# A change to a kernel

A Trainium2 kernel in raw Bass. Each change is traced through the code before it is run; then its result is given, and at the end why.

## The inputs

The reference program's inputs, by name, type and shape:

~~~text
L0_attn_a_inputs_q: float32 [8, 512, 256]
L0_attn_a_Wq: float32 [256, 256]
L0_attn_a_bq: float32 [256]
L0_attn_a_Wk: float32 [256, 256]
L0_attn_a_bk: float32 [256]
L0_attn_a_Wv: float32 [256, 256]
L0_attn_a_bv: float32 [256]
L0_attn_a_Wo: float32 [256, 256]
L0_attn_a_bo: float32 [256]
L0_attn_b_in_proj_w: float32 [1024, 256]
L0_attn_b_conv_w: float32 [512, 512, 4]
L0_attn_b_conv_b: float32 [512]
L0_attn_b_dt_w: float32 [512, 512]
L0_attn_b_dt_b: float32 [512]
L0_attn_b_A_log: float32 [512, 16]
L0_attn_b_D: float32 [512]
L0_attn_b_B_w: float32 [16, 512]
L0_attn_b_C_w: float32 [16, 512]
L0_attn_b_out_w: float32 [256, 512]
L0_ffn_Wr: float32 [256, 8]
L0_ffn_br: float32 [8]
L0_ffn_W1: float32 [8, 256, 512]
L0_ffn_b1: float32 [8, 512]
L0_ffn_W2: float32 [8, 512, 256]
L0_ffn_b2: float32 [8, 256]
~~~

## The kernel

This version passes the check below. Parts that the changes do not touch are left out, as marked.

~~~python
from contextlib import ExitStack
import concourse.bass as bass
from concourse import mybir
P = 128
BATCH, SEQ, D = 8, 512, 256
TOK = BATCH * SEQ
NCH = TOK // P
CPB = SEQ // P
KD = D // P
HEAD = 16
HPT = P // HEAD
E, HID = 8, 512
KH = HID // P
DI, NS, TAPS = 512, 16, 4
KI = DI // P
TILES = NCH + E - 1
TURNS = TILES // 2
XB = 8
XT = XB // 2
PAD = TAPS - 1
# ... lines 21 to 23 left out
I32 = mybir.dt.int32
U32 = mybir.dt.uint32
ALU = mybir.AluOpType
ACT = mybir.ActivationFunctionType
AX = mybir.AxisListType
ds = bass.DynSlice
RC, RA, AHEAD = 2, 5, 3
SLOTS = NS * KI
PAIRS, PE_PAIRS = NS // 2, 3
# ... lines 33 to 54 left out
CLIP_AT = (36, 44, 50, 56)
WT_AT = (39, 46, 52, 58)
BTC_AT = 41
GATE_AT = (45, 51, 57, 60)
# ... lines 59 to 73 stand in the diff
        def S(name):
            if name not in sems:
                sems[name] = ctx.enter_context(nc.semaphore(name))
# ... lines 77 to 85 stand in the diff
        ident = cst[:, C_ID:C_ID + P]
        tri, ones = cst[:, C_TRI:C_TRI + P], cst[:, C_ONE:C_ONE + P]
        blk = cst[:, C_BLK:C_BLK + P]
        heads = cst[:, C_BLK:C_BLK + P].rearrange("p (h m) -> p h m", h=HPT)[:, :, 0]
        tapw = sb("tapw", [P, TAPS, KD, DI])
        zw = sb("zw", [P, KD, DI])
        dtw = sb("dtw", [P, KI, DI])
        bcw = sb("bcw", [P, KI, 2 * NS])
        outw = sb("outw", [P, KI, D])
        a_neg = sb("a_neg", [P, KI, NS])
        mvec = sb("mvec", [P, 3, KI])
        far = sb("far", [P, KI * NS])
        far_sum = sb("far_sum", [P, 1])
        far_flag = sb("far_flag", [P, 1], I32)
        m_bt = [sb(f"m_bt{i}", [P, CPB, NS]) for i in range(2)]
# ... lines 101 to 109 stand in the diff
                self.at = at
            def take(self, n):
                v = arena[:, self.at:self.at + n]
                self.at += n
                assert self.at <= AR, self.at
                return v
        fs = Space(0)
        w1 = fs.take(E * KD * HID).rearrange("p (e k h) -> p e k h", e=E, k=KD)
        w2 = fs.take(E * KH * D).rearrange("p (e k d) -> p e k d", e=E, k=KH)
        b2 = fs.take(E * D).rearrange("p (e d) -> p e d", e=E)
        FEED = fs.at
        s = Space(FEED)
# ... lines 122 to 127 left out
        a_xt = s.take(KD * SEQ).rearrange("p (k t) -> p k t", k=KD)
        a_eq = s.take(KD * SEQ).rearrange("p (k t) -> p k t", k=KD)
        a_rq = s.take(KD * SEQ).rearrange("p (k t) -> p k t", k=KD)
        a_qf = s.take(KD * SEQ).rearrange("p (k t) -> p k t", k=KD)
        a_k = s.take(CPB * D).rearrange("p (c d) -> p c d", c=CPB)
        a_ek = s.take(CPB * D).rearrange("p (c d) -> p c d", c=CPB)
        a_v = s.take(CPB * KD * (P + 1)).rearrange("p (c k n) -> p c k n", c=CPB, k=KD)
        a_kv = s.take(KD * (P + HPT)).rearrange("p (k n) -> p k n", k=KD)
# ... lines 136 to 161 stand in the diff
        m_u = [u.rearrange("p (k t) -> p k t", k=KI) for u in u_raw]
        m_xn = [u[:, 0:CPB * D].rearrange("p (c d) -> p c d", c=CPB) for u in u_raw]
        m_dt = [s.take(KI * SEQ).rearrange("p (k t) -> p k t", k=KI) for _ in range(2)]
        m_sz = s.take(KI * SEQ).rearrange("p (k t) -> p k t", k=KI)
        m_xt = [s.take(KD * (SEQ + PAD)).rearrange("p (k t) -> p k t", k=KD) for _ in range(2)]
        m_wt = [s.take(CPB * DI).rearrange("p (c d) -> p c d", c=CPB) for _ in range(2)]
        m_dbt = [s.take(CPB * DI).rearrange("p (c d) -> p c d", c=CPB) for _ in range(2)]
        m_a = [s.take(SEQ) for _ in range(RA)]
        m_he = [s.take(KI * SEQ).rearrange("p (k t) -> p k t", k=KI) for _ in range(3)]
        m_ho = [s.take(KI * SEQ).rearrange("p (k t) -> p k t", k=KI) for _ in range(2)]
# ... lines 172 to 178 stand in the diff
        def row(c):
            return ds(c, 1) if not isinstance(c, int) else slice(c, c + 1)
        def load_ffn(eng, r):
            for e in range(E):
                eng.dma_start(w1[:, e], T["W1"][e].rearrange("(k p) h -> p k h", p=P)).then_inc(S(f"ld_ffn{r}"), 16)
                eng.dma_start(w2[:, e], T["W2"][e].rearrange("(k p) d -> p k d", p=P)).then_inc(S(f"ld_ffn{r}"), 16)
            eng.dma_start(b2, T["b2"].partition_broadcast(P)).then_inc(S(f"ld_ffn{r}"), 16)
        LD_FFN = 16 * (2 * E + 1)
        @block.sync
        def _(sp):
            xin = T["x"].rearrange("b (c p) d -> p b c d", p=P)
            for b in range(BATCH):
                if b == 1:
                    sp.dma_start(cst[:, :], T["cst"]).then_inc(S("ld_cst"), 16)
# ... lines 193 to 226 stand in the diff
                sp.dma_start(x[:, b * CPB:(b + 1) * CPB, :],
                             x_mid[b * SEQ:(b + 1) * SEQ].rearrange("(c p) d -> p c d", p=P))\
                    .then_inc(S(f"ld_mid{min(b, 1)}"), 16)
            for b in range(BATCH):
                sp.wait_ge(S("m_bchi"), b + 1)
                sp.dma_start(c_rows[b % 2], m_bc[NS:2 * NS, :]).then_inc(S("m_cst"), 16)
                sp.wait_ge(S("m_cst"), 16 * (b + 1))
                for n in range(NS):
# ... lines 235 to 261 stand in the diff
                g.tensor_tensor(xv, xv, bo.unsqueeze(1).to_broadcast([P, CPB, D]), ALU.add).then_inc(S("a_bias"), 1)
            g.wait_ge(S("ld_a"), 16 * 7)
# ... lines 264 to 284 stand in the diff
                g.memset(xt[:, :, 0:PAD], 0.0).then_inc(S("m_zero"), 1)
            def c_product(i):
                h = m_ho[i // 2 % 2] if i % 2 else m_he[i // 2 % 3]
                g.wait_ge(S("m_scan"), KI * (i + 1))
                g.wait_ge(S(f"m_cl{i % RC}"), 16 * (i // RC + 1))
                g.tensor_tensor(h, h, m_c[i % RC].unsqueeze(1).to_broadcast([P, KI, SEQ]), ALU.mult)\
                    .then_inc(S("m_cp"), 1)
            for pair in range(BATCH * NS // 2):
                c_product(2 * pair)
# ... lines 294 to 300 stand in the diff
            a.dma_start(wqkv[:, :, 0:D], T["Wq"].rearrange("(k p) n -> p k n", p=P)).then_inc(S("ld_a"), 16)
            a.dma_start(wqkv[:, :, D:2 * D], T["Wk"].rearrange("(k p) n -> p k n", p=P)).then_inc(S("ld_a"), 16)
            a.dma_start(wqkv[:, :, 2 * D:3 * D], T["Wv"].rearrange("(k p) n -> p k n", p=P)).then_inc(S("ld_a"), 16)
            a.dma_start(wo, T["Wo"].rearrange("(k p) n -> p k n", p=P)).then_inc(S("ld_a"), 16)
            a.dma_start(bkv, T["bkv"].partition_broadcast(P)).then_inc(S("ld_a"), 16)
            a.dma_start(bo, T["bo"].partition_broadcast(P)).then_inc(S("ld_a"), 16)
            a.dma_start(bq, T["bq"]).then_inc(S("ld_a"), 16)
            a.dma_start(wr[:, :, :], T["Wr"].rearrange("(k p) e -> p k e", p=P)).then_inc(S("ld_r"), 16)
            a.dma_start(br[:, :], T["br"].partition_broadcast(P)).then_inc(S("ld_r"), 16)
            a.dma_start(b1t[:, :, :], T["b1"]).then_inc(S("ld_r"), 16)
            a.wait_ge(S("ld_x1"), 16 * (BATCH - 1))
            for dst, name in ((zw, "zw"), (dtw, "dtw"), (bcw, "bcw"), (outw, "outw")):
                a.dma_start(dst[:, :, :], T[name].rearrange("(k p) n -> p k n", p=P)).then_inc(S("ld_m"), 16)
            a.dma_start(a_neg[:, :, :], T["A_log"]).then_inc(S("ld_m"), 16)
            a.dma_start(mvec[:, :, :], T["mvec"]).then_inc(S("ld_m"), 16)
            def xt_copy(b):
                a.wait_ge(S("a_tr"), b + 1)
                if not (isinstance(b, int) and b == 0):
                    a.wait_ge(S("a_kvp"), CPB * b)
                for k in range(KD):
                    last = a.activation(a_xt[:, k, :], ps[k][:, :], ACT.Copy)
                last.then_inc(S("a_xt"), 1)
            def attention(b, before, more):
                a.wait_ge(S("a_q"), b + 1)
                if not (isinstance(b, int) and b == 0):
# ... lines 326 to 330 left out
                if before:
                    o_copy(b - 1)
                a.wait_ge(S("a_kb"), CPB * b + CPB)
                if not (isinstance(b, int) and b == 0):
# ... lines 335 to 338 left out
            def o_copy(b):
                a.wait_ge(S("a_otr"), b + 1)
                if not (isinstance(b, int) and b == 0):
                    a.wait_ge(S("a_ymm"), b)
                for k in range(KD):
                    last = a.activation(a_ot[:, k, :], ps[2 + k][:, :], ACT.Copy)
                last.then_inc(S("a_ot"), 1)
            a.wait_ge(S("ld_a"), 16 * 7)
            xt_copy(0)
            attention(0, False, True)
            with a.Fori(1, BATCH - 1) as b:
# ... lines 350 to 355 stand in the diff
                    if b >= 2:
                        a.wait_ge(S("f_lgmm"), BATCH * r + b - 1)
                    for k in range(KD):
                        last = a.activation(f_xt[b % 2][:, k, :], ps[2 * (b % 2) + k][:, :], ACT.Copy)
                    last.then_inc(S("f_xt"), 1)
# ... lines 361 to 371 stand in the diff
                    a.activation(a_neg[:, :, :], a_neg[:, :, :], ACT.Copy, scale=-1.0).then_inc(S("m_aexp"), 1)
                    a.activation(mvec[:, 1, :], mvec[:, 1, :], ACT.Copy, scale=0.5).then_inc(S("m_aexp"), 1)
                def xt(par, n):
                    a.wait_ge(S(f"f{r}_tr{par}"), n + 1)
                    a.wait_ge(S(f"f{r}_h{par}"), n)
                    a.activation(t_xt[par], ps[par][:, 0:KD * P].rearrange("p (k t) -> p k t", k=KD), ACT.Copy)\
# ... lines 378 to 385 left out
                def expert(j):
                    return a.value_load(tile_e[0:1, ds(j, 1)] if not isinstance(j, int) else tile_e[0:1, j:j + 1],
                                        min_val=0, max_val=E - 1)
                H = TILES // 2
                a.wait_ge(S("f_pos"), r + 1)
                xt(0, 0)
                xt(1, 0)
                def turn(i, more):
                    relu(expert(2 * i), 0, i)
                    xt(0, i + 1)
                    relu(expert(2 * i + 1), 1, i)
                    if more:
                        xt(1, i + 1)
                turn(0, True)
                with a.Fori(1, H - 1) as i:
                    turn(i, True)
# ... lines 402 to 407 stand in the diff
                    if n >= 2:
                        a.wait_ge(S("m_y0"), KI * (n - 1))
                i = CPB * n + c
                a.activation(m_xn[n % 2][:, c, :], x[:, i, :], ACT.Identity, bias=nw[2][:, i:i + 1],
                             scale=rstd[:, i:i + 1]).then_inc(S("m_xn"), 1)
            def m_xtcopy(n, k):
                a.wait_ge(S("m_xtr"), KD * n + k + 1)
                a.activation(m_xt[n % 2][:, k, PAD:], ps[XT_BANK[k]][:, :], ACT.Copy).then_inc(S("m_xtc"), 1)
# ... lines 416 to 419 left out
            def m_bchi(n):
# ... lines 421 to 423 left out
                a.activation(m_bc[0:2 * NS, :], ps[BC_BANK][0:2 * NS, :], ACT.Copy).then_inc(S("m_bchi"), 1)
            def m_utevac(n, o):
                a.wait_ge(S("m_utr"), KI * n + o + 1)
                a.activation(m_wt[n % 2][:, :, o * P:(o + 1) * P],
                             ps[UT_BANK[o]][:, :].rearrange("p (c d) -> p c d", c=CPB), ACT.Copy)\
                    .then_inc(S("m_utc"), 1)
            def m_thevac(n, o):
# ... lines 431 to 434 left out
                a.activation(dt, dt, ACT.Copy, bias=0.5, scale=0.5).then_inc(S("m_dt0"), 1)
# ... lines 436 to 448 left out
            def m_input(i, c):
                b, n = i // NS, i % NS
# ... lines 451 to 455 left out
                a.activation(m_dbt[i % 2][:, c, :], m_wt[b % 2][:, c, :], ACT.Copy, bias=1e-6,
# ... lines 457 to 496 left out
        def _(v):
            chain = S("v_chain")
            count = [0]
            def link(ins):
                count[0] += 1
                ins.then_inc(chain, 1)
                v.wait_ge(chain, count[0])
# ... lines 504 to 536 left out
            def a_kvbias(b):
                if not (isinstance(b, int) and b == 0):
                    v.wait_ge(S("a_kvmm"), b)
                for c in range(CPB):
# ... lines 541 to 543 left out
                    v.tensor_tensor(a_k[:, c, :], ps[4 + c % 2][:, 0:D], bkv[:, 0:D], ALU.add).then_inc(S("a_kb"), 1)
# ... lines 545 to 550 left out
            def a_normalise(b):
# ... lines 552 to 563 left out
                for bank, u0, n in AT_BANKS:
                    g = ps[bank][:, 0:n * (P + HPT)].rearrange("p (u n) -> p u n", u=n)
                    last = v.tensor_tensor(o[:, u0:u0 + n], g[:, :, 0:P].rearrange("p u (h m) -> p u h m", h=HPT),
                                           a_nr[:, u0 * HPT:(u0 + n) * HPT].rearrange("p (u h) -> p u h", u=n)
                                           .unsqueeze(3).to_broadcast([P, n, HPT, HEAD]), ALU.mult)
                last.then_inc(S("a_o"), 1)
            def a_qfeature(b):
                v.wait_ge(S("a_eq"), b + 1)
                if not (isinstance(b, int) and b == 0):
                    v.wait_ge(S("a_at"), b)
                v.scalar_tensor_tensor(out=a_qf, in0=a_eq, scalar=1.0, in1=a_rq, op0=ALU.min, op1=ALU.add)\
                    .then_inc(S("a_qf"), 1)
            def a_mask(b):
                v.wait_ge(S("a_kvmm"), b + 1)
                for k in range(KD):
                    g = ps[4][:, k * (P + 1):(k + 1) * (P + 1)]
                    v.tensor_tensor(a_kv[:, k, 0:P], g[:, 0:P], blk, ALU.mult)
                    last = v.tensor_scalar(a_kv[:, k, P:P + HPT], heads, g[:, P:P + 1], None, ALU.mult)
                last.then_inc(S("a_mask"), 1)
            def a_update(b):
                v.wait_ge(S("a_ymm"), b + 1)
                v.wait_ge(S("a_bias"), b + 1)
                for h in range(2):
                    c = CPB * b + 2 * h
                    xv = x[:, ds(c, 2) if not isinstance(b, int) else slice(c, c + 2), :]
                    last = v.tensor_tensor(xv, ps[6 + h][:, :].rearrange("p (c d) -> p c d", c=2), xv, ALU.add)
# ... lines 590 to 593 left out
                last.then_inc(S("a_xupd"), 1)
            def attention(b, before, more):
                if more:
                    a_norm(b + 1)
                if before:
# ... lines 599 to 602 left out
                if before:
# ... lines 604 to 608 left out
            v.wait_ge(S("ld_x1"), 16 * (BATCH - 1))
            first_stats(CPB, NCH)
            v.wait_ge(S("ld_a"), 16 * 7)
            v.wait_ge(S("ld_cst"), 16)
            v.wait_ge(S("a_vone"), 1)
            attention(0, False, True)
            with v.Fori(1, BATCH - 1) as b:
                attention(b, True, True)
# ... lines 617 to 623 stand in the diff
                for b in range(BATCH):
                    if b >= 2:
                        v.wait_ge(S("f_tr"), BATCH * r + b - 1)
                    for c in range(CPB):
                        last = ln_apply(f_xn[b % 2][:, c, :], CPB * b + c)
                    last.then_inc(S("f_xn"), 1)
# ... lines 630 to 635 left out
                v_log = ps[7][:, 0:NCH * E].rearrange(ce, e=E)
                link(v.tensor_tensor(lg, v_log, br[:, :].unsqueeze(1).to_broadcast([P, NCH, E]), ALU.add))
                link(v.tensor_reduce(r_mx, lg, AX.X, ALU.max))
                top = r_mx.unsqueeze(2).to_broadcast([P, NCH, E])
                link(v.tensor_tensor(eq, lg, top, ALU.is_equal))
                v.tensor_tensor(lg, lg, top, ALU.subtract).then_inc(S("f_lg"), 1)
                link(v.tensor_tensor(eq, eq, cst[:, C_DESC:C_DESC + E].unsqueeze(1).to_broadcast([P, NCH, E]), ALU.mult))
                link(v.tensor_reduce(r_m2, eq, AX.X, ALU.max))
                v.tensor_tensor(oh, eq, r_m2.unsqueeze(2).to_broadcast([P, NCH, E]), ALU.is_equal)\
                    .then_inc(S("f_oh"), 1)
                v.wait_ge(S("f_ex"), r + 1)
                link(v.tensor_reduce(r_se, ex, AX.X, ALU.add))
                link(v.reciprocal(r_mx, r_se))
                link(v.tensor_copy(pmax, r_mx))
                v.wait_ge(S("f_rank"), r + 1)
                link(v.tensor_copy(tot, ps[6][:, 0:NCH * E].rearrange("p (c e) -> p e c", e=E)))
                link(v.tensor_tensor_scan(out=r_cum, data0=cst[:, C_RST:C_RST + E * NCH], data1=r_tot, initial=0.0,
                                          op0=ALU.mult, op1=ALU.add))
                link(v.tensor_tensor(r_cmp.rearrange(ec, e=E), cum[:, :, NCH - 1:NCH].to_broadcast([P, E, NCH]),
                                     cst[:, C_THR:C_THR + NCH].unsqueeze(1).to_broadcast([P, E, NCH]), ALU.is_gt))
                link(v.tensor_reduce(r_tl, r_cmp.rearrange(ec, e=E), AX.X, ALU.add))
                link(v.tensor_tensor_scan(out=r_te, data0=ones[:, 0:E], data1=r_tl, initial=0.0,
                                          op0=ALU.mult, op1=ALU.add))
                v.tensor_tensor(r_ba, r_te, r_tl, ALU.subtract)
                link(v.tensor_tensor(cum, cum, tot, ALU.subtract))
                link(v.tensor_scalar(r_ba, r_ba, float(P), -1.0, ALU.mult, ALU.add))
                link(v.tensor_tensor(cum, cum, r_ba.unsqueeze(2).to_broadcast([P, E, NCH]), ALU.add))
                link(v.tensor_tensor(pm, ps[5][:, 0:NCH * E].rearrange(ce, e=E), r_cum.rearrange("p (e c) -> p c e", e=E),
# ... lines 664 to 687 stand in the diff
                    e = v.value_load(tile_e[0:1, ds(j, 1)] if not isinstance(j, int) else tile_e[0:1, j:j + 1],
                                     min_val=0, max_val=E - 1)
                    v.wait_ge(S(f"f{r}_ymm{par}"), k + 1)
                    if not (isinstance(k, int) and k == 0):
# ... lines 692 to 727 stand in the diff
                first_stats(lo, hi)
                v.scalar_tensor_tensor(out=nw[2][:, lo:hi], in0=mean[:, lo:hi], scalar=-1.0, in1=rstd[:, lo:hi],
                                       op0=ALU.mult, op1=ALU.mult).then_inc(S("m_stat0"), 1)
            m_stats(0, CPB)
            v.wait_ge(S("m_aexp"), 3)
            link(v.tensor_scalar(far[:, :], a_neg[:, :, :].rearrange("p k s -> p (k s)"), -5.0, None, ALU.is_lt))
            v.tensor_reduce(far_sum[:, :], far[:, :], AX.X, ALU.add).then_inc(S("m_far"), 1)
            v.wait_ge(S("m_farsum"), 1)
            link(v.tensor_copy(far_flag[:, :], ps[7][:, 0:1]))
# ... lines 737 to 739 left out
            def m_btcopy(n):
                v.wait_ge(S("m_btr"), n + 1)
                v.tensor_copy(m_bt[n % 2][:, :, :], ps[BT_BANK][:, :].rearrange("p (c j) -> p c j", c=CPB)[:, :, 0:NS])\
                    .then_inc(S("m_btc"), 1)
            def m_weigh(n, o):
# ... lines 745 to 747 left out
                v.tensor_tensor(w, ps[DTT_BANK[o]][:, :].rearrange("p (c d) -> p c d", c=CPB), w, ALU.mult)\
                    .then_inc(S("m_wt"), 1)
            def m_gate(b, o):
                v.wait_ge(S("m_zth"), KI * b + o + 1)
                v.scalar_tensor_tensor(out=m_sz[:, o, :], in0=m_sz[:, o, :], scalar=1.0,
                                       in1=ps[Z_BANK[o]][:, :], op0=ALU.add, op1=ALU.mult).then_inc(S("m_sz"), 1)
            def m_skip(b, k):
                v.wait_ge(S("m_nsum"), KI * (PE_PAIRS * (b + 1) - 1) + k + 1)
                v.scalar_tensor_tensor(out=ps[4 + k][:, :], in0=m_u[b % 2][:, k, :], scalar=mvec[:, 2, k:k + 1],
                                       in1=ps[4 + k][:, :], op0=ALU.mult, op1=ALU.add).then_inc(S("m_y0"), 1)
            def m_add(pair, k):
# ... lines 759 to 765 left out
                v.tensor_tensor(ps[4 + k][:, :], ps[4 + k][:, :], m_he[pair % 3][:, k, :], ALU.add)\
                    .then_inc(S("m_add"), 1)
            def m_final(b, k):
                v.wait_ge(S("m_add"), KI * ((PAIRS - PE_PAIRS) * (b + 1) - 1) + k + 1)
                v.wait_ge(S("m_sz"), KI * b + k + 1)
                v.scalar_tensor_tensor(out=m_sz[:, k, :], in0=ps[4 + k][:, :], scalar=0.5, in1=m_sz[:, k, :],
                                       op0=ALU.mult, op1=ALU.mult).then_inc(S("m_y"), 1)
            def m_update(b, h, bank):
# ... lines 774 to 776 left out
                v.tensor_tensor(xv, ps[bank][:, :].rearrange("p (c d) -> p c d", c=2), xv, ALU.add)\
                    .then_inc(S("m_xupd"), 1)
                if h == 0:
                    return
                v.wait_ge(S("m_xupd"), 2 * b + 2)
# ... lines 782 to 791 left out
            def m_scan(g, clip):
# ... lines 793 to 807 left out
                v.tensor_tensor_scan(out=h[:, k, :], data0=m_a[g % RA], data1=ps[2 + g % 2][:, :],
                                     initial=0.0, op0=ALU.mult, op1=ALU.add).then_inc(S("m_scan"), 1)
# ... lines 810 to 844 left out
        def _(t):
# ... lines 846 to 870 left out
            def a_attend(b):
                t.wait_ge(S("a_qf"), b + 1)
                t.wait_ge(S("a_mask"), b + 1)
                if not (isinstance(b, int) and b == 0):
                    t.wait_ge(S("a_xadd"), b)
                for bank, u0, n in AT_BANKS:
                    for u in range(u0, u0 + n):
                        c, k = u // KD, u % KD
                        at = (u - u0) * (P + HPT)
                        last = t.matmul(ps[bank][:, at:at + P + HPT], a_qf[:, k, c * P:(c + 1) * P], a_kv[:, k, :],
# ... lines 881 to 903 left out
            def attention(b, before, more):
                a_query(b)
                if before:
                    a_attend(b - 1)
                a_keyvalue(b)
                if before:
# ... lines 910 to 914 left out
            t.wait_ge(S("ld_cst"), 16)
# ... lines 916 to 919 left out
            with t.Fori(1, BATCH - 1) as b:
                attention(b, True, True)
            attention(BATCH - 1, True, False)
# ... lines 923 to 928 stand in the diff
                    t.wait_ge(S("a_xupd"), BATCH)
                else:
                    t.wait_ge(S("m_stat"), BATCH)
                for b in range(BATCH):
                    t.wait_ge(S("f_xn"), BATCH * r + b + 1)
                    if b >= 2:
                        t.wait_ge(S("f_xt"), BATCH * r + b - 1)
                    for k in range(KD):
                        for c in range(CPB):
                            last = turned(ps[2 * (b % 2) + k][:, c * P:(c + 1) * P], f_xn[b % 2][:, c, :], k, c)
# ... lines 939 to 941 left out
                logits(r, BATCH - 1)
                t.wait_ge(S("f_oh"), r + 1)
                t.matmul(ps[5][:, 0:NCH * E], tri, r_oh, start=True, stop=True)
# ... lines 945 to 961 stand in the diff
                        t.wait_ge(S(f"f{r}_xt{par}"), n)
                    for k in range(KD):
                        last = turned(ps[par][:, k * P:(k + 1) * P], t_n[par], k, 0)
                    last.then_inc(S(f"f{r}_tr{par}"), 1)
                def expert(j):
                    return t.value_load(tile_e[0:1, ds(j, 1)] if not isinstance(j, int) else tile_e[0:1, j:j + 1],
# ... lines 968 to 983 left out
                def second(j, par, n):
                    e = expert(j)
                    t.wait_ge(S(f"f{r}_relu{par}"), n + 1)
                    t.wait_ge(S(f"f{r}_y{par}"), n)
# ... lines 988 to 992 left out
                H = TILES // 2
                t.wait_ge(S(f"ld_ffn{r}"), LD_FFN)
                t.wait_ge(S("f_pos"), r + 1)
# ... lines 996 to 998 left out
                def turn(i, more):
                    turn_hidden(0, i)
                    first(2 * i + 1, 1, i)
                    tr(0, i + 1)
                    second(2 * i, 0, i)
                    turn_hidden(1, i)
                    first(2 * i + 2, 0, i + 1)
                    if more:
                        tr(1, i + 1)
                    second(2 * i + 1, 1, i)
                turn(0, True)
                with t.Fori(1, H - 1) as i:
                    turn(i, True)
                turn(H - 1, False)
                turn_hidden(0, H)
                second(TILES - 1, 0, H)
            def logits(r, b):
                t.wait_ge(S("f_xt"), BATCH * r + b + 1)
                for c in range(CPB):
                    j = (CPB * b + c) * E
                    for k in range(KD):
                        last = t.matmul(ps[7][:, j:j + E], f_xt[b % 2][:, k, c * P:(c + 1) * P], wr[:, k, :],
# ... lines 1021 to 1026 stand in the diff
                    if n:
                        t.wait_ge(S("m_wt"), KI * n)
                elif n >= 2:
                    t.wait_ge(S("m_sz"), KI * (n - 1))
# ... lines 1031 to 1033 left out
            def m_conv(n, o, i):
                if o == 0 and i == 0:
                    t.wait_ge(S("m_xtc"), KD * n + 1)
                if o == 0 and i == TAPS:
# ... lines 1038 to 1040 left out
                d, k = i // TAPS, i % TAPS
                mm = t.matmul(ps[CONV_BANK[o]][:, :], tapw[:, k, d, o * P:(o + 1) * P], m_xt[n % 2][:, d, k:k + SEQ],
                              start=(i == 0), stop=(i == TAPS * KD - 1))
                if i == TAPS * KD - 1:
# ... lines 1045 to 1050 left out
            def m_bcmm(n, k):
                if k == 0:
                    t.wait_ge(S("m_utc"), KI * (n + 1))
                mm = t.matmul(ps[BC_BANK][0:2 * NS, :], bcw[:, k, :], m_u[n % 2][:, k, :], start=(k == 0), stop=(k == KI - 1))
                if k == KI - 1:
                    mm.then_inc(S("m_bcmm"), 1)
            def m_dtmm(n, o, k):
                if k == 0:
                    if o == 0 and n >= 2:
                        t.wait_ge(S("m_xupd"), 2 * (n - 2) + 1)
# ... lines 1061 to 1074 left out
            def m_bturn(n):
                t.wait_ge(S("m_bchi"), n + 1)
                if n >= 2:
                    t.wait_ge(S("m_xupd"), 2 * (n - 1))
                for c in range(CPB):
                    last = t.transpose(ps[BT_BANK][:, c * P:c * P + 2 * NS], m_bc[0:2 * NS, c * P:(c + 1) * P],
                                       ident[0:2 * NS, 0:2 * NS])
# ... lines 1082 to 1087 left out
            def m_zmm(b, o, k):
                end = b == BATCH - 1
                if k == 0:
                    if o == 0:
                        t.wait_ge(S("m_xupd" if end else "m_btc"), 2 * b if end else b + 2)
                    if o == 1:
                        t.wait_ge(S("m_xupd" if end else "m_wt"), 2 * b - 1 if end else KI * (b + 1) + 2)
# ... lines 1095 to 1136 left out
            def m_prep(n, q):
                for o in range(KI):
                    for i in range(TAPS * KD):
# ... lines 1140 to 1186 left out
def kernel(**inputs):
    import numpy as np
# ... lines 1189 to 1191 left out
    def a(name):
        return np.asarray(inputs[name])
    def cols(v):
        return v.reshape(-1, P).T
    cst = np.zeros((P, C_ALL), np.float32)
    i = np.arange(P)
    cst[:, C_ID:C_ID + P] = i[:, None] == i
    cst[:, C_TRI:C_TRI + P] = i[:, None] <= i
    cst[:, C_ONE:C_ONE + P] = 1
    cst[:, C_BLK:C_BLK + P] = i[:, None] // HEAD == i // HEAD
# ... lines 1202 to 1209 stand in the diff
        "x": a("L0_attn_a_inputs_q"),
        "Wq": a("L0_attn_a_Wq"), "Wk": a("L0_attn_a_Wk"), "Wv": a("L0_attn_a_Wv"), "Wo": a("L0_attn_a_Wo"),
        "bq": cols(a("L0_attn_a_bq")),
        "bkv": np.concatenate([a("L0_attn_a_bk"), a("L0_attn_a_bv")]),
# ... lines 1214 to 1217 left out
        "ip_x": a(B + "in_proj_w")[0:DI],
        "zw": a(B + "in_proj_w")[DI:2 * DI].T,
        "conv": a(B + "conv_w").transpose(2, 1, 0),
        "dtw": a(B + "dt_w").T,
        "bcw": np.concatenate([a(B + "B_w"), a(B + "C_w")]).T,
        "outw": a(B + "out_w").T,
        "A_log": a(B + "A_log").reshape(KI, P, NS).transpose(1, 0, 2),
        "mvec": np.stack([cols(a(B + "conv_b")), cols(a(B + "dt_b")), cols(a(B + "D"))], 1),
    }
    nc = bacc.Bacc("TRN2", target_bir_lowering=False, num_devices=1)
    T, feed = {}, {}
    for name, v in arrays.items():
        v = np.ascontiguousarray(v)
        feed[f"in_{name}"] = v
        T[name] = nc.dram_tensor(f"in_{name}", v.shape, mb.dt.from_np(v.dtype), kind="ExternalInput").ap()
    T["out"] = nc.dram_tensor("out_x", (BATCH, SEQ, D), mb.dt.float32, kind="ExternalOutput").ap()
    build(nc, T)
    r = run(nc, [feed], core_ids=[0])
    return r.results[0]["out_x"]
~~~

## The check

Each version is built for the chip and then run in the instruction-level simulator with its race detector on. The run must end, and the outputs must be finite and agree with the reference within bounds. A version can fail by a data race, a semaphore race, a deadlock, NaN or inf, wrong values, a read of memory that it has not written, or a refusal by the build. The simulator fills memory that was never written with NaN and refuses most reads of bytes that still belong to an earlier tile.

## Change 1, to the kernel above

~~~diff
--- before.py
+++ after.py
@@ -59,15 +59,17 @@
 XT_BANK, CONV_BANK, UT_BANK, OUT_BANK = (0, 1), (0, 1, 0, 1), (0, 1, 0, 1), (0, 1)
 BC_BANK, BT_BANK, DT_BANK, DTT_BANK, Z_BANK = 1, 1, (0, 0, 1, 0), (0, 0, 1, 0), (1, 0, 1, 1)
 AT_BANKS = ((6, 0, 3), (7, 3, 3), (1, 6, 2))
+V_TOK, V_PMAX, V_MEAN, V_RSTD, NV = 0, 1, 2, 3, 4
+COLS = 40
+GROUP = 8
 C_ID, C_TRI, C_ONE, C_BLK = 0, P, 2 * P, 3 * P
 C_RST = 4 * P
 C_THR = C_RST + E * NCH
 C_DESC = C_THR + NCH
 C_IOTA = C_DESC + E
-C_TOK = C_IOTA + 40
-C_ALL = C_TOK + NCH
-X_MEAN, X_RSTD, X_PMAX, X_TOK = D, D + 1, D + 2, D + 3
-XW = D + 4
+C_TOK = C_IOTA + COLS
+C_LANE = C_TOK + NCH
+C_ALL = C_LANE + P
 def build(nc, T):
     with ExitStack() as ctx:
         sems = {}
@@ -77,9 +79,9 @@
             return sems[name]
         def sb(name, shape, dt=F32):
             return ctx.enter_context(nc.sbuf_tensor(name, shape, dt))
-        x_all = sb("x", [P, NCH, XW])
-        x = x_all[:, :, 0:D]
-        mean, rstd, pmax = [x_all[:, :, i] for i in (X_MEAN, X_RSTD, X_PMAX)]
+        x = sb("x", [P, NCH, D])
+        vals = sb("vals", [P, NCH, NV])
+        mean, rstd, pmax = [vals[:, :, i] for i in (V_MEAN, V_RSTD, V_PMAX)]
         cst = sb("cst", [P, C_ALL])
         stats = sb("stats", [P, NCH, 6])
         nw = [sb(f"nw{i}", [P, NCH]) for i in range(4)]
@@ -101,9 +103,8 @@
         wr = sb("wr", [P, KD, E])
         br = sb("br", [P, E])
         b1t = sb("b1t", [P, E, KH])
-        pos = sb("pos", [P, NCH], U32)
-        tile_e = sb("tile_e", [P, 40], I32)
-        AR = 34900
+        tile_e = sb("tile_e", [P, COLS], I32)
+        AR = 34850
         arena = sb("arena", [P, AR])
         class Space:
             def __init__(self, at):
@@ -136,26 +137,33 @@
         a_nr = s.take(CPB * KD * HPT)
         a_o = s.take(CPB * D).rearrange("p (c d) -> p c d", c=CPB)
         a_ot = s.take(KD * SEQ).rearrange("p (k t) -> p k t", k=KD)
-        pad = s.take(XW)
+        zero_row = s.take(D)
         s = Space(FEED)
         f_xn = [s.take(CPB * D).rearrange("p (c d) -> p c d", c=CPB) for _ in range(2)]
         tail = s.at
         f_xt = [s.take(KD * SEQ).rearrange("p (k t) -> p k t", k=KD) for _ in range(2)]
+        router = s.at
         r_lg, r_eq, r_ex, r_oh, r_pm, r_tot, r_cum, r_cmp = [s.take(NCH * E) for _ in range(8)]
         r_mx, r_se, r_m2, r_pf = [s.take(NCH) for _ in range(4)]
         r_tl, r_te, r_ba = [s.take(E) for _ in range(3)]
-        assert s.at <= AR - KI * (DI + D)
+        r_cmp2, r_te40, r_hi, r_ge, r_col = s.take(COLS * E), s.take(COLS), s.take(NCH), s.take(NCH * COLS), s.take(COLS)
+        tabs = s.take(NV * COLS).rearrange("p (v j) -> p v j", v=NV)
+        idx = s.take(COLS).bitcast(U32)
+        r_h = [r_ge[:, i * GROUP * COLS:(i + 1) * GROUP * COLS].rearrange("p (c j) -> p c j", c=GROUP) for i in range(2)]
+        r_val = [s.take(GROUP * NV * COLS).rearrange("p (c v j) -> p c v j", c=GROUP, v=NV) for _ in range(2)]
+        assert s.at <= AR - 2 * KI * DI - KI * D, s.at
+        r_lo = [q.rearrange("p c d -> p (c d)").rearrange("p (c l) -> p c l", c=GROUP) for q in f_xn]
         s = Space(tail)
-        r_cmp2, r_te40 = s.take(40 * E), s.take(40)
-        s = Space(tail)
-        t_x = [s.take(XW) for _ in range(XB)]
+        t_x = [s.take(D) for _ in range(XB)]
         t_n = [s.take(D) for _ in range(2)]
         t_xt = [s.take(KD * P).rearrange("p (k t) -> p k t", k=KD) for _ in range(2)]
+        assert s.at <= router + 4 * NCH * E, s.at
+        s = Space(AR - 2 * KI * DI - KI * D - 5 * HID)
         t_h = [s.take(HID) for _ in range(2)]
         t_ht = [s.take(HID).rearrange("p (k t) -> p k t", k=KH) for _ in range(2)]
         t_y = [s.take(D) for _ in range(2)]
-        s = Space(AR - KI * (DI + D))
-        cw = s.take(KI * DI).rearrange("p (k n) -> p k n", k=KI)
+        s = Space(AR - 2 * KI * DI - KI * D)
+        cw = [s.take(KI * DI).rearrange("p (k n) -> p k n", k=KI) for _ in range(2)]
         ipw = s.take(KI * D).rearrange("p (k n) -> p k n", k=KI)
         s = Space(0)
         u_raw = [s.take(KI * SEQ) for _ in range(2)]
@@ -172,7 +180,7 @@
         m_c = [s.take(SEQ) for _ in range(RC)]
         m_bc = s.take(SEQ)
         ps = [ctx.enter_context(nc.psum_tensor(f"ps{i}", [P, 512], F32)) for i in range(8)]
-        xs = [nc.dram_tensor(f"sorted_rows{r}", (TILES * P, XW), F32, kind="Internal").ap() for r in range(2)]
+        xs = [nc.dram_tensor(f"rows{r}", (TOK + 1, D), F32, kind="Internal").ap() for r in range(2)]
         c_rows = [nc.dram_tensor(f"c_rows{i}", (NS, SEQ), F32, kind="Internal").ap() for i in range(2)]
         x_mid = nc.dram_tensor("residual", (TOK, D), F32, kind="Internal").ap()
         block = ctx.enter_context(nc.Block())
@@ -193,34 +201,18 @@
                 sp.dma_start(x[:, b * CPB:(b + 1) * CPB, :], xin[:, b]).then_inc(S(f"ld_x{min(b, 1)}"), 16)
             sp.wait_ge(S("ld_x1"), 16 * (BATCH - 1))
             load_ffn(sp, 0)
-            sp.wait_ge(S("a_xupd"), BATCH)
-            sp.wait_ge(S("xs_padded"), 32)
+            def store_rows(r, b):
+                sp.dma_start(xs[r][b * SEQ:(b + 1) * SEQ].rearrange("(c p) d -> p c d", p=P),
+                             x[:, b * CPB:(b + 1) * CPB, :]).then_inc(S(f"f{r}_rows"), 16)
+            for b in range(BATCH):
+                sp.wait_ge(S("a_xupd"), b + 1)
+                store_rows(0, b)
+            sp.wait_ge(S("row_zeroed"), 32)
             sp.dma_start(ipw, T["ip_x"].rearrange("(k p) d -> p k d", p=P)).then_inc(S("ld_ipw"), 16)
             for k in range(TAPS):
-                if k:
-                    sp.wait_ge(S("tap_mm"), KD * k)
-                sp.dma_start(cw, T["conv"][k].rearrange("(k p) d -> p k d", p=P)).then_inc(S(f"ld_cw{k}"), 16)
-            def tiles_loop(r):
-                def at(j):
-                    return xs[r][j * P:(j + 1) * P] if isinstance(j, int) else xs[r][ds(j * P, P)]
-                def load(k, kmod, par):
-                    if not (isinstance(k, int) and k < XT):
-                        sp.wait_ge(S(f"f{r}_st{par}"), 16 * (k - XT + 1))
-                    sp.dma_start(t_x[2 * kmod + par], at(2 * k + par)).then_inc(S(f"f_x{2 * kmod + par}"), 16)
-                sp.wait_ge(S("f_scat"), 16 * NCH * (r + 1))
-                for k in range(XT):
-                    load(k, k, 0)
-                    load(k, k, 1)
-                whole = TURNS // XT
-                with sp.Fori(1, whole) as i:
-                    for m in range(XT):
-                        load(XT * i + m, m, 0)
-                        load(XT * i + m, m, 1)
-                for k in range(XT * whole, TURNS + 1):
-                    load(k, k % XT, 0)
-                    if k < TURNS:
-                        load(k, k % XT, 1)
-            tiles_loop(0)
+                if k >= 2:
+                    sp.wait_ge(S("tap_mm"), KD * (k - 1))
+                sp.dma_start(cw[k % 2], T["conv"][k].rearrange("(k p) d -> p k d", p=P)).then_inc(S(f"ld_cw{k}"), 16)
             sp.wait_ge(S("f0_st0"), 16 * (TURNS + 1))
             sp.wait_ge(S("f0_st1"), 16 * TURNS)
             for b in range(BATCH):
@@ -235,27 +227,24 @@
                     i = NS * b + n
                     if i >= RC:
                         sp.wait_ge(S("m_cp"), i - RC + 1)
+                    if n == NS - 4 and b:
+                        sp.wait_ge(S("m_xupd"), 2 * b)
+                        store_rows(1, b - 1)
                     sp.dma_start(m_c[i % RC], c_rows[b % 2][n].partition_broadcast(P)).then_inc(S(f"m_cl{i % RC}"), 16)
             sp.wait_ge(S("m_xupd"), 2 * BATCH)
+            store_rows(1, BATCH - 1)
             load_ffn(sp, 1)
-            tiles_loop(1)
             sp.wait_ge(S("f1_st0"), 16 * (TURNS + 1))
             sp.wait_ge(S("f1_st1"), 16 * TURNS)
         @block.gpsimd
         def _(g):
             g.memset(a_v[:, :, :, P:P + 1], 1.0).then_inc(S("a_vone"), 1)
-            g.memset(pad, 0.0).then_inc(S("zero"), 1)
+            g.memset(zero_row, 0.0).then_inc(S("zero"), 1)
+            g.wait_ge(S("ld_cst"), 16)
+            g.tensor_copy(vals[:, :, V_TOK], cst[:, C_TOK:C_TOK + NCH]).then_inc(S("tok"), 1)
             g.wait_ge(S("zero"), 1)
-            g.wait_ge(S("ld_cst"), 16)
-            g.tensor_copy(x_all[:, :, X_TOK:X_TOK + 1].bitcast(U32), cst[:, C_TOK:C_TOK + NCH].unsqueeze(2))\
-                .then_inc(S("tok"), 1)
-            g.tensor_scalar(pad[:, X_TOK:X_TOK + 1].bitcast(U32), pad[:, X_TOK:X_TOK + 1], float(TOK), None, ALU.add)\
-                .then_inc(S("tok"), 1)
-            g.wait_ge(S("tok"), 2)
-            g.wait_ge(S("ld_x1"), 16 * (BATCH - 1))
             for r in range(2):
-                g.dma_start(xs[r].rearrange("(n p) d -> p n d", p=P), pad.unsqueeze(1).to_broadcast([P, TILES, XW]))\
-                    .then_inc(S("xs_padded"), 16)
+                g.dma_start(xs[r][TOK:TOK + 1], zero_row[0:1, :]).then_inc(S("row_zeroed"), 16)
             def a_bias(b):
                 g.wait_ge(S("a_xn"), b + 1)
                 xv = x[:, ds(CPB * b, CPB) if not isinstance(b, int) else slice(CPB * b, CPB * b + CPB), :]
@@ -264,21 +253,25 @@
             a_bias(0)
             with g.Fori(1, BATCH) as b:
                 a_bias(b)
-            def scatter(r):
-                g.wait_ge(S("f_pos"), r + 1)
-                g.wait_ge(S("xs_padded"), 32)
-                for c in range(NCH):
-                    g.indirect_dma_start(out=xs[r], out_offset=bass.IndirectOffsetOnAxis(ap=pos[:, c:c + 1], axis=0),
-                                         in_=x_all[:, c, :], in_offset=None).then_inc(S("f_scat"), 16)
+            def gather(r, j):
+                g.indirect_dma_start(out=t_x[j % XB], out_offset=None, in_=xs[r],
+                                     in_offset=bass.IndirectOffsetOnAxis(ap=idx[:, j:j + 1], axis=0))\
+                    .then_inc(S(f"f_x{j % XB}"), 16)
             def send_tiles(r):
+                g.wait_ge(S(f"f{r}_rows"), 16 * BATCH)
+                g.wait_ge(S("row_zeroed"), 32)
+                g.wait_ge(S("f_idx"), r + 1)
+                for j in range(XB):
+                    gather(r, j)
                 for j in range(TILES):
                     k, par = j // 2, j % 2
                     g.wait_ge(S(f"f{r}_y{par}"), k + 1)
-                    place = bass.IndirectOffsetOnAxis(ap=t_x[j % XB][:, X_TOK:X_TOK + 1].bitcast(U32), axis=0)
                     g.indirect_dma_start(out=x_mid if r == 0 else T["out"].rearrange("b s d -> (b s) d"),
-                                         out_offset=place, in_=t_y[par], in_offset=None, bounds_check=TOK - 1,
+                                         out_offset=bass.IndirectOffsetOnAxis(ap=idx[:, j:j + 1], axis=0),
+                                         in_=t_y[par], in_offset=None, bounds_check=TOK - 1,
                                          oob_is_err=False).then_inc(S(f"f{r}_st{par}"), 16)
-            scatter(0)
+                    if j + XB < TILES:
+                        gather(r, j + XB)
             send_tiles(0)
             g.wait_ge(S("m_stat0"), 1)
             for xt in m_xt:
@@ -294,7 +287,6 @@
                 c_product(2 * pair + 1)
                 g.wait_ge(S("m_cp"), 2 * pair + 2)
                 g.tensor_tensor(m_he[pair % 3], m_he[pair % 3], m_ho[pair % 2], ALU.add).then_inc(S("m_q"), 1)
-            scatter(1)
             send_tiles(1)
         @block.scalar
         def _(a):
@@ -350,6 +342,11 @@
                 attention(b, True, True)
             attention(BATCH - 1, True, False)
             o_copy(BATCH - 1)
+            def tap_copy(k):
+                for d in range(KD):
+                    n = KD * k + d
+                    a.wait_ge(S("tap_mm"), n + 1)
+                    a.activation(tapw[:, k, d, :], ps[n % 2][:, :], ACT.Copy).then_inc(S("tapw"), 1)
             def feed(r):
                 for b in range(BATCH):
                     a.wait_ge(S("f_tr"), BATCH * r + b + 1)
@@ -361,11 +358,8 @@
                 a.wait_ge(S("f_lg"), r + 1)
                 a.activation(r_ex, r_lg, ACT.Exp).then_inc(S("f_ex"), 1)
                 if r == 0:
-                    for k in range(TAPS):
-                        for d in range(KD):
-                            n = KD * k + d
-                            a.wait_ge(S("tap_mm"), n + 1)
-                            a.activation(tapw[:, k, d, :], ps[n % 2][:, :], ACT.Copy).then_inc(S("tapw"), 1)
+                    for k in range(TAPS // 2):
+                        tap_copy(k)
                     a.wait_ge(S("ld_m"), 16 * 6)
                     a.activation(a_neg[:, :, :], a_neg[:, :, :], ACT.Exp).then_inc(S("m_aexp"), 1)
                     a.wait_ge(S("m_aexp"), 1)
@@ -402,6 +396,8 @@
                 turn(H - 1, False)
                 relu(expert(TILES - 1), 0, H)
             feed(0)
+            for k in range(TAPS // 2, TAPS):
+                tap_copy(k)
             def m_norm(n, c):
                 if c == 0:
                     a.wait_ge(S("m_stat0"), min(n, 1) + 1)
@@ -617,7 +613,6 @@
             attention(BATCH - 1, True, False)
             a_normalise(BATCH - 1)
             a_update(BATCH - 1)
-            v.wait_ge(S("xs_padded"), 32)
             def feed(r, updated, n_updated):
                 v.wait_ge(S(updated), n_updated)
                 layer_norm_scales()
@@ -664,24 +659,46 @@
                                      ALU.add))
                 link(v.tensor_tensor(pm, pm, oh, ALU.mult))
                 link(v.tensor_reduce(r_pf, pm, AX.X, ALU.add))
-                v.tensor_copy(pos[:, :], r_pf)
+                iota = cst[:, C_IOTA:C_IOTA + COLS]
+                ge = r_ge.rearrange("p (c j) -> p c j", j=COLS)
+                link(v.tensor_scalar(r_col, iota, float(P), None, ALU.mult))
+                link(v.tensor_tensor(ge, r_pf.unsqueeze(2).to_broadcast([P, NCH, COLS]),
+                                     r_col.unsqueeze(1).to_broadcast([P, NCH, COLS]), ALU.is_ge))
+                link(v.tensor_reduce(r_hi, ge, AX.X, ALU.add))
+                link(v.tensor_scalar(r_hi, r_hi, -1.0, None, ALU.add))
+                link(v.scalar_tensor_tensor(out=r_pf, in0=r_hi, scalar=-float(P), in1=r_pf, op0=ALU.mult, op1=ALU.add))
+                v.wait_ge(S("tok"), 1)
+                for i in range(NCH // GROUP):
+                    cs = slice(GROUP * i, GROUP * (i + 1))
+                    if i >= 2:
+                        v.wait_ge(S("f_inv"), NCH // GROUP * r + i - 1)
+                    v.tensor_tensor(r_lo[i % 2], cst[:, C_LANE:C_LANE + P].unsqueeze(1).to_broadcast([P, GROUP, P]),
+                                    r_pf[:, cs].unsqueeze(2).to_broadcast([P, GROUP, P]), ALU.is_equal)
+                    link(v.tensor_tensor(r_h[i % 2], iota.unsqueeze(1).to_broadcast([P, GROUP, COLS]),
+                                         r_hi[:, cs].unsqueeze(2).to_broadcast([P, GROUP, COLS]), ALU.is_equal))
+                    v.tensor_tensor(r_val[i % 2], r_h[i % 2].unsqueeze(2).to_broadcast([P, GROUP, NV, COLS]),
+                                    vals[:, cs, :].unsqueeze(3).to_broadcast([P, GROUP, NV, COLS]), ALU.mult)\
+                        .then_inc(S("f_hot"), 1)
                 c2 = r_cmp2.rearrange("p (j e) -> p j e", e=E)
-                link(v.tensor_tensor(c2, cst[:, C_IOTA:C_IOTA + 40].unsqueeze(2).to_broadcast([P, 40, E]),
-                                     r_te.unsqueeze(1).to_broadcast([P, 40, E]), ALU.is_ge))
+                link(v.tensor_tensor(c2, iota.unsqueeze(2).to_broadcast([P, COLS, E]),
+                                     r_te.unsqueeze(1).to_broadcast([P, COLS, E]), ALU.is_ge))
                 link(v.tensor_reduce(r_te40, c2, AX.X, ALU.add))
                 v.tensor_scalar(tile_e[:, :], r_te40, float(E - 1), None, ALU.min).then_inc(S("f_pos"), 1)
+                v.wait_ge(S("f_inv"), NCH // GROUP * (r + 1))
+                link(v.tensor_scalar(r_col, ps[4][:, 0:COLS], float(TOK), None, ALU.add))
+                v.tensor_copy(idx, r_col).then_inc(S("f_idx"), 1)
+                link(v.tensor_copy(tabs, ps[4][:, 0:NV * COLS].rearrange("p (v j) -> p v j", v=NV)))
                 def hid(par, n):
                     v.wait_ge(S(f"f{r}_h{par}"), n + 1)
                     v.wait_ge(S(f"f{r}_ht{par}"), n)
                     v.tensor_copy(t_h[par], ps[2 + par][:, :]).then_inc(S(f"f{r}_hc{par}"), 1)
-                def norm(k, n, kmod, par):
-                    q = 2 * kmod + par
-                    tx = t_x[q]
-                    before = r * ((TILES - q + XB - 1) // XB)
-                    v.wait_ge(S(f"f_x{q}"), 16 * (n + before + 1))
-                    if not (isinstance(k, int) and k == 0):
+                def norm(k, par):
+                    j = 2 * k + par
+                    uses = r * ((TILES - j % XB + XB - 1) // XB) + j // XB + 1
+                    v.wait_ge(S(f"f_x{j % XB}"), 16 * uses)
+                    if k:
                         v.wait_ge(S(f"f{r}_tr{par}"), k)
-                    v.tensor_scalar(t_n[par], tx[:, 0:D], tx[:, X_MEAN:X_MEAN + 1], tx[:, X_RSTD:X_RSTD + 1],
+                    v.tensor_scalar(t_n[par], t_x[j % XB], tabs[:, V_MEAN, j:j + 1], tabs[:, V_RSTD, j:j + 1],
                                     ALU.subtract, ALU.mult).then_inc(S(f"f{r}_n{par}"), 1)
                 def bias(k, par):
                     j = 2 * k + par
@@ -692,36 +709,27 @@
                         v.wait_ge(S(f"f{r}_st{par}"), 16 * k)
                     v.tensor_tensor(t_y[par], ps[6 + par][:, 0:D], b2[:, row(e), :].rearrange("p a d -> p (a d)"), ALU.add)\
                         .then_inc(S(f"f{r}_yb{par}"), 1)
-                def result(k, kmod, par):
-                    tx = t_x[2 * kmod + par]
+                def result(k, par):
+                    j = 2 * k + par
                     v.wait_ge(S(f"f{r}_yb{par}"), k + 1)
-                    v.scalar_tensor_tensor(out=t_y[par], in0=t_y[par], scalar=tx[:, X_PMAX:X_PMAX + 1], in1=tx[:, 0:D],
-                                           op0=ALU.mult, op1=ALU.add).then_inc(S(f"f{r}_y{par}"), 1)
+                    v.scalar_tensor_tensor(out=t_y[par], in0=t_y[par], scalar=tabs[:, V_PMAX, j:j + 1],
+                                           in1=t_x[j % XB], op0=ALU.mult, op1=ALU.add).then_inc(S(f"f{r}_y{par}"), 1)
                 v.wait_ge(S(f"ld_ffn{r}"), LD_FFN)
-                v.wait_ge(S("f_pos"), r + 1)
-                norm(0, 0, 0, 0)
-                norm(0, 0, 0, 1)
+                norm(0, 0)
+                norm(0, 1)
                 hid(0, 0)
-                def turn(k, n, kmod):
-                    norm(k + 1, n, (kmod + 1) % XT, 0)
+                for k in range(TURNS):
+                    norm(k + 1, 0)
                     hid(1, k)
                     bias(k, 0)
-                    if not (isinstance(k, int) and k == TURNS - 1):
-                        norm(k + 1, n, (kmod + 1) % XT, 1)
-                    result(k, kmod, 0)
+                    if k < TURNS - 1:
+                        norm(k + 1, 1)
+                    result(k, 0)
                     hid(0, k + 1)
                     bias(k, 1)
-                    result(k, kmod, 1)
-                for k in range(XT - 1):
-                    turn(k, 0, k)
-                whole = (TURNS - XT) // XT
-                with v.Fori(1, whole + 1) as i:
-                    for m in range(XT):
-                        turn(XT * i - 1 + m, i, (XT - 1 + m) % XT)
-                for k in range(XT * whole + XT - 1, TURNS):
-                    turn(k, (k + 1) // XT, k % XT)
+                    result(k, 1)
                 bias(TURNS, 0)
-                result(TURNS, TURNS % XT, 0)
+                result(TURNS, 0)
             feed(0, "a_xupd", BATCH)
             v.wait_ge(S("ld_mid0"), 16)
             def m_stats(lo, hi):
@@ -923,6 +931,16 @@
             a_attend(BATCH - 1)
             a_oturn(BATCH - 1, BATCH - 1)
             a_out(BATCH - 1)
+            def tap(k):
+                t.wait_ge(S(f"ld_cw{k}"), 16)
+                for d in range(KD):
+                    n = KD * k + d
+                    if n >= 2:
+                        t.wait_ge(S("tapw"), n - 1)
+                    for c in range(KI):
+                        last = t.matmul(ps[n % 2][:, :], ipw[:, c, d * P:(d + 1) * P], cw[k % 2][:, c, :],
+                                        start=(c == 0), stop=(c == KI - 1))
+                    last.then_inc(S("tap_mm"), 1)
             def feed(r):
                 t.wait_ge(S("ld_r"), 16 * 3)
                 if r == 0:
@@ -945,17 +963,17 @@
                 t.matmul(ps[6][:, 0:NCH * E], ones, r_oh, start=True, stop=True).then_inc(S("f_rank"), 1)
                 if r == 0:
                     t.wait_ge(S("ld_ipw"), 16)
-                    for k in range(TAPS):
-                        t.wait_ge(S(f"ld_cw{k}"), 16)
-                        for d in range(KD):
-                            n = KD * k + d
-                            if n >= 2:
-                                t.wait_ge(S("tapw"), n - 1)
-                            for c in range(KI):
-                                last = t.matmul(ps[n % 2][:, :], ipw[:, c, d * P:(d + 1) * P], cw[:, c, :],
-                                                start=(c == 0), stop=(c == KI - 1))
-                            last.then_inc(S("tap_mm"), 1)
-                    t.wait_ge(S("tapw"), TAPS * KD)
+                    for k in range(TAPS // 2):
+                        tap(k)
+                for i in range(NCH // GROUP):
+                    t.wait_ge(S("f_hot"), NCH // GROUP * r + i + 1)
+                    for c in range(GROUP):
+                        last = t.matmul(ps[4][:, 0:NV * COLS], r_lo[i % 2][:, c, :],
+                                        r_val[i % 2][:, c].rearrange("p v j -> p (v j)"),
+                                        start=(i == 0 and c == 0), stop=(i == NCH // GROUP - 1 and c == GROUP - 1))
+                    last.then_inc(S("f_inv"), 1)
+                if r == 0:
+                    t.wait_ge(S("tapw"), KD * TAPS // 2)
                 def tr(par, n):
                     t.wait_ge(S(f"f{r}_n{par}"), n + 1)
                     if not (isinstance(n, int) and n == 0):
@@ -1021,6 +1039,9 @@
                                         start=(k == 0), stop=(k == KD - 1))
                 last.then_inc(S("f_lgmm"), 1)
             feed(0)
+            for k in range(TAPS // 2, TAPS):
+                tap(k)
+            t.wait_ge(S("tapw"), TAPS * KD)
             def m_turn(n, k):
                 if k == 0:
                     t.wait_ge(S("m_xn"), CPB * (n + 1))
@@ -1202,8 +1223,9 @@
     cst[:, C_RST:C_RST + E * NCH] = np.arange(E * NCH) % NCH != 0
     cst[:, C_THR:C_THR + NCH] = np.arange(NCH) * P
     cst[:, C_DESC:C_DESC + E] = E - np.arange(E)
-    cst[:, C_IOTA:C_IOTA + 40] = np.arange(40)
-    cst[:, C_TOK:C_TOK + NCH] = np.arange(NCH) * P + i[:, None]
+    cst[:, C_IOTA:C_IOTA + COLS] = np.arange(COLS)
+    cst[:, C_LANE:C_LANE + P] = i
+    cst[:, C_TOK:C_TOK + NCH] = np.arange(NCH) * P + i[:, None] - TOK
     B = "L0_attn_b_"
     arrays = {
         "cst": cst,
~~~

### Trace

1. Hunks in order.
- Constants: `C_LANE` added, `XW` and the `X_*` columns gone, `NV` = 4, `COLS` = 40, `GROUP` = 8.
- SBUF: `x` loses four columns, `vals` is added, `pos` goes, `AR` falls to 34850.
- Arena: `zero_row`, `tabs`, `idx`, `r_h`, `r_val`, `r_lo`, moved `t_*`, two `cw` buffers.
- DRAM: `rows{r}` of 4097 rows.
- sync: `store_rows`, doubled `cw`, `tiles_loop` removed.
- gpsimd: token column, zero row, `gather` inside `send_tiles`, `scatter` removed.
- scalar: `tap_copy` split around `feed(0)`.
- vector: inverse tables, `f_hot`, `f_idx`, unrolled turns, two waits removed (`xs_padded`, `f_pos`).
- tensor: `tap` split, `f_inv` matmuls in `ps[4]`.
- host: `C_LANE` and `C_TOK - TOK`.

2. SBUF total in words: x 8192, vals 128, cst 1008, stats 192, nw 128, tapw 4096, zw 1024, dtw 2048, bcw 128, outw 1024, a_neg 64, mvec 12, far 64, two flags 2, m_bt 128, wr/br/b1t 56, tile_e 40, arena 34850. The sum is 53184 words, 212736 bytes. Usable space is about 208 KiB (212992 bytes), as the Trainium skill's SBUF page puts it. Rounding the three small tensors to 32 bytes adds 72. It fits, with about 184 bytes left of that figure.

3. Does the m space still fit 34850? 4096+4096+2048+2060+4096+4096+2560+6144+4096+1024+512 = 34828. It fits.

4. Router space: FEED = 18432, tail = 20480, router = 22528. The eight arrays end at 24576, the small ones at 24728, `r_cmp2` to `r_col` at 26440, `tabs` at 26600, `idx` at 26640, `r_val` at 29200. The bound is 34850-4096-1024 = 29730, so the assert holds. The `t_x`/`t_n`/`t_xt` space ends at 23552, and `router + 4*256` is 23552, so equality passes. `t_h`, `t_ht` and `t_y` take 27170 to 29730. They miss `tabs` and `idx`.

5. Overlaps. `t_x` lies on `f_xt`: gathers wait for `f_idx`, which follows `f_inv`, which PE raises after all logits. `t_n` lies on `r_lg`/`r_eq`: scalar's Exp is closed by `f_ex`. `t_xt` lies on `r_ex`/`r_oh`: PE read `r_oh` before `f_rank`, and `r_ex` was reduced before `f_hot`. `t_h` and `t_ht` lie on `r_val`: vector waits for all `f_inv` before `hid`, and relu follows later matmuls. These close.

6. With `v.wait_ge(S("xs_padded"), 32)` gone, can feed writes hit `zero_row` while its DMA reads? The named attention buffers after FEED, before `zero_row`, sum to 9560. The weights and biases loaded (`wqkv`, `wo`, `bkv`, `bo`, `bq`) need 2818 more. `zero_row` therefore starts no lower than 30810, above 29730. Only `cw[0]` can cover it, and sync runs `wait_ge(S("row_zeroed"), 32)` first. Closed.

7. `cw` lives longer. k=2 waits `tap_mm` ≥ 2, so tap 0 has been read; k=3 waits for 4. Both come from the taps inside `feed(0)`, so sync proceeds. Taps 2 and 3 run after the expert loop; regions above 29730 are next written by `m_ho`, `m_c` and `m_bc`, each behind later PE work. Banks 0/1: PE waits `tapw` ≥ 4 before `tr`. After the loop, does tap(2) overwrite `ps[0]` while scalar reads it? The last transposes were consumed through `t_xt` before the last first-layer matmuls; their opening waits are in left-out lines, but those matmuls need `t_xt`, which scalar writes by reading the same bank. Closed on the data dependence. `tapw` ≥ 8 then precedes `m_turn`.

8. Table arithmetic. `r_pf` is zero-based: base times 128 minus 1 plus the inclusive rank. `r_hi` counts j with pos ≥ 128j, less one. Position 0 gives 0, 200 gives 1 and lane 72, 4991 gives 38 and lane 127. Matmul c sums over tokens: out[lane, v*40+j]. An empty place gives 0, and 0 + 4096 picks the zero row; a token gives (token-4096)+4096. Padding has rstd 0 and pmax 0, so it stays finite. `bounds_check=TOK - 1` drops its store. The gather reaches row 4096 of 4097.

9. Who writes `vals`? V_TOK comes from gpsimd after `ld_cst`, closed by `wait_ge(S("tok"), 1)`. Mean and rstd come from the statistics, pmax from a linked copy. `r_lo` fills 1024 words of each `f_xn`, whose transposes ended before `f_rank`.

10. Groups 0 to 3: at i=2 vector waits `f_inv` ≥ 4r+1, so group 0 has been read before slot 0 is rewritten; i=3 waits for 4r+2. PE waits for 4r+i+1. `r_lo` is not linked, but the later `r_val` instruction carries `f_hot`, and the skill's PSUM page calls VectorE's queue strict FIFO; a linked `r_h` completion also stands between. `r_h` aliases `r_ge`, whose only reader is linked. The r_val operation has three free dimensions [8, 4, 40], the rank `a_normalise` also prints.

11. `ps[4]`: the matmul writes 160 columns, one start and one stop. Vector copies `tabs` with a link before `hid(0, 0)`, and `turn_hidden` needs `t_h` from that, so no bank conflict. For r=1, `f_hot` places PE after vector's `m_final` reads.

12. Vector no longer waits for `f_pos` before loading `tile_e`. Is the read early? The `tile_e` write is followed by a linked `r_col` and a linked `tabs` copy, whose completions vector waits for. FIFO order closes it.

13. Gathers: j=0..7 first, then j+8 after y(j). At k=3, `norm(4, 0)` needs tile 8, gathered after y of tile 0, long issued. Tile 38 is gathered after y(30). For r=1, slot 0 has 5 earlier uses, slot 6 has 5, slot 7 has 4, matching the formula. A gather into slot q follows its last reader through `f{r}_y`, and only one is in flight per semaphore.

14. `store_rows(0, b)` follows `a_xupd` ≥ b+1; the reload of `x` follows `f0_st`, which follows the gathers and `f0_rows` ≥ 128. `store_rows(1, b-1)` waits `m_xupd` ≥ 2b at n=12 and so holds back c loads. Does that close a cycle? `m_bturn(b+1)` already waits for `m_xupd` ≥ 2b, and its copy has slot 41, scan n=10. For b=7 `m_zmm` waits `m_xupd` ≥ 14 for the gate at slot 45, n=11. Both are before n=12, so no cycle shows.

15. `value_load` is now unrolled on vector, 39 loads per round with short lives; register allocation is the builder's.

16. No fault was found. The riskiest new access is the gather through `idx` into `t_x`, closed by `g.wait_ge(S("f_idx"), r + 1)` and the `f{r}_y` waits. What remains is the tight SBUF total and the unseen slot schedule. The forecast is a pass.

Verdict before the run: it passes the check (chance of passing: 80 in 100).

### Result

The version passed the check. It also gave the right result on a Trainium2 chip.

## Why change 1 passed

A near version failed with a data race:

~~~text
RaceCondition: Single-core race (core 0)
WRITE(arena) without proper synchronization with prior op READ(arena) that updates row_zeroed to 32, but this WRITE only waited on row_zeroed >= 0. Both are SDMA packets (numbered per (queue, engine) ring, over the whole run, in the order their producers registered them): prior is packets on SWDGE queue 0 (qPoolDynamic) engines 0,1,2,3,4,5,6,7,8,9,10,11,12,13,14,15 (#1 on engine 0); current is packets on HWDGE queue of SP (qSPDynamicHW) engines 0,1,2,3,4,5,6,7,8,9,10,11,12,13,14,15 (#36 on engine 0): different DMA queues, and nothing but a waited semaphore orders packets across queues. Remedy: [cut]
[cut]
~~~

From that version to this one:

~~~diff
--- before.py
+++ after.py
@@ -150,5 +150,5 @@
         tabs = s.take(NV * COLS).rearrange("p (v j) -> p v j", v=NV)
         idx = s.take(COLS).bitcast(U32)
-        r_h = s.take(GROUP * COLS).rearrange("p (c j) -> p c j", c=GROUP)
+        r_h = [r_ge[:, i * GROUP * COLS:(i + 1) * GROUP * COLS].rearrange("p (c j) -> p c j", c=GROUP) for i in range(2)]
         r_val = [s.take(GROUP * NV * COLS).rearrange("p (c v j) -> p c v j", c=GROUP, v=NV) for _ in range(2)]
         assert s.at <= AR - 2 * KI * DI - KI * D, s.at
@@ -208,4 +208,5 @@
                 sp.wait_ge(S("a_xupd"), b + 1)
                 store_rows(0, b)
+            sp.wait_ge(S("row_zeroed"), 32)
             sp.dma_start(ipw, T["ip_x"].rearrange("(k p) d -> p k d", p=P)).then_inc(S("ld_ipw"), 16)
             for k in range(TAPS):
@@ -674,7 +675,7 @@
                     v.tensor_tensor(r_lo[i % 2], cst[:, C_LANE:C_LANE + P].unsqueeze(1).to_broadcast([P, GROUP, P]),
                                     r_pf[:, cs].unsqueeze(2).to_broadcast([P, GROUP, P]), ALU.is_equal)
-                    link(v.tensor_tensor(r_h, iota.unsqueeze(1).to_broadcast([P, GROUP, COLS]),
+                    link(v.tensor_tensor(r_h[i % 2], iota.unsqueeze(1).to_broadcast([P, GROUP, COLS]),
                                          r_hi[:, cs].unsqueeze(2).to_broadcast([P, GROUP, COLS]), ALU.is_equal))
-                    v.tensor_tensor(r_val[i % 2], r_h.unsqueeze(2).to_broadcast([P, GROUP, NV, COLS]),
+                    v.tensor_tensor(r_val[i % 2], r_h[i % 2].unsqueeze(2).to_broadcast([P, GROUP, NV, COLS]),
                                     vals[:, cs, :].unsqueeze(3).to_broadcast([P, GROUP, NV, COLS]), ALU.mult)\
                         .then_inc(S("f_hot"), 1)
~~~

The place most likely to break was `zero_row`, which shares arena bytes with the convolution staging. Pool reads it in two DMAs, `g.dma_start(xs[r][TOK:TOK + 1], zero_row[0:1, :])`, which raise `row_zeroed` to 32. SP then loads `ipw` and `cw` at the top of the arena. `sp.wait_ge(S("row_zeroed"), 32)` stands before all of those loads, so both reads are complete first.

The near version lacks that line. Its message names an SP write to `arena` that "only waited on row_zeroed >= 0" against the read that brings the count to 32. `a_xupd` orders attention's work, not Pool's DMAs.

The message does not name the load. Likely it is `cw[1]`: if ring numbers start at 0 and each DMA is one packet, 34 earlier SP DMAs put `ipw` at 34, `cw[0]` at 35 and `cw[1]` at 36.

Before the change, `sp.wait_ge(S("xs_padded"), 32)` protected the same place. The deciding rule, as the message puts it, is that "nothing but a waited semaphore orders packets across queues"; the Trainium skill's DMA page likewise has the issuing engine wait on the first DMA's completion semaphore before it issues the dependent DMA.

The near version also differs in `r_h`, which was a single buffer. The message shown does not mention it.

The trace in hindsight. The forecast was right. Step 6 decided it: it asked who still protects `zero_row` and quoted the `row_zeroed` wait.

Step 6 is false in "Only `cw[0]` can cover it". 30810 is a lower bound. `cw[0]` ends at 31778 and `cw[1]` runs to 33826, so `cw[1]` is possible too, and likely by the packet number. The wait covers both.

Step 2's "about 184 bytes left" omits the arena: under its own 32-byte rounding, 139400 bytes gain 24.

Step 6 rested on left-out takes, step 7 partly on left-out waits, and step 14 on the unprinted slot schedule ("slot 41, scan n=10"). The pass settles for this build and run the doubts on space, `value_load` registers and that schedule.

To carry over. When a change removes or renames a semaphore that guarded a DMA's source in a shared arena, list every later compute write and every later DMA from another queue that can write those bytes, and check that its issuing engine is ordered behind the reader's full completion count, by its own wait or through a chain of waits.
